# Semaphore declarations and line layout in the attention-range, recurrence and perceptron stages

A Trainium2 kernel in raw Bass, reviewed for correctness before it was run.

## The reference

~~~python
import numpy as np
import jax
import jax.numpy as jnp
def _softmax(x, axis=-1):
    return jax.nn.softmax(x, axis=axis)
def _gelu(x):
    return jax.nn.gelu(x, approximate=True)
def _silu(x):
    return jax.nn.silu(x)
def _sigmoid(x):
    return jax.nn.sigmoid(x)
def _layernorm(x, axis=-1, eps=1e-05):
    m = jnp.mean(x, axis=axis, keepdims=True)
    v = jnp.var(x, axis=axis, keepdims=True)
    return (x - m) / jnp.sqrt(v + eps)
def _scatter_add(tgt, idx, src, axis=0):
    return tgt.at[idx].add(src)
def _segment_sum(src, seg, n):
    return jax.ops.segment_sum(src, seg, n)
kernel_name = 'mk_adj_preln_d4_adj_r2_0ffb12'
def setup_inputs(seed: int=0):
    np.random.seed(seed)
    _w = jnp.asarray
    def _rec_inputs():
        import jax
        import jax.numpy as jnp
        _gk = jax.random.key(seed)
        x = 7.22e-05 + 1 * jax.random.normal(jax.random.fold_in(_gk, 1), (8, 2048, 128), jnp.float32)
        _w = (1.0 + jnp.arange(2048, dtype=jnp.float32)) ** (-0.5)
        _w = _w / _w.mean()
        _pij = jnp.clip(0.0078125 * _w[:, None] * _w[None, :], 0.0, 1.0)
        _a = jax.random.uniform(jax.random.fold_in(_gk, 2), (2048, 2048)) < _pij
        _a = jnp.logical_or(_a, jnp.swapaxes(_a, -1, -2))
        _a = jnp.logical_or(_a, jnp.eye(2048, dtype=bool))
        _af = _a.astype(jnp.float32)
        _af = _af * jax.random.uniform(jax.random.fold_in(_gk, 3), (2048, 2048), jnp.float32, 0.05, 0.119748)
        adj = _af
        return (x, adj)
    x, adj = _rec_inputs()
    def _L0_gnn_setup():
        import jax, jax.numpy as jnp
        import numpy as np
        B, N, F_IN, F_OUT = (8, 2048, 128, 128)
        key = jax.random.key(seed)
        k1, k2, k3 = jax.random.split(key, 3)
        H = jax.random.normal(k1, (B, N, F_IN), dtype=jnp.float32)
        W = jax.random.normal(k2, (F_IN, F_OUT), dtype=jnp.float32) * (1.0 / np.sqrt(F_IN))
        A = jax.random.normal(k3, (N, N), dtype=jnp.float32) * (1.414 * np.sqrt(2.0 / (N + N)))
        return {'H': H, 'W': W, 'A': A}
    _L0_gnn_all = _L0_gnn_setup()
    _L0_gnn_in = {k: v for k, v in _L0_gnn_all.items() if k in ('W',)}
    del _L0_gnn_all
    def _L1_gnn_setup():
        import jax, jax.numpy as jnp
        import numpy as np
        ALPHA = 0.2
        key = jax.random.key(seed)
        k1, k2, k3, k4 = jax.random.split(key, 4)
        B, N, Fin, Fout = (8, 1024, 128, 128)
        h = jax.random.normal(k1, (B, N, Fin), dtype=jnp.float32)
        adj = jax.random.randint(k2, (N, N), 0, 2).astype(jnp.float32)
        adj = jnp.maximum(adj, jnp.eye(N, dtype=jnp.float32))
        def xavier(k, shape, gain=1.414):
            fan_in, fan_out = (shape[0], shape[1])
            a = gain * np.sqrt(6.0 / (fan_in + fan_out))
            return jax.random.uniform(k, shape, dtype=jnp.float32, minval=-a, maxval=a)
        W = xavier(k3, (Fin, Fout))
        a = xavier(k4, (2 * Fout, 1))
        return {'h': h, 'adj_matrix': adj, 'W': W, 'a': a}
    _L1_gnn_all = _L1_gnn_setup()
    _L1_gnn_in = {k: v for k, v in _L1_gnn_all.items() if k in ('W', 'a')}
    del _L1_gnn_all
    def _L2_gnn_setup():
        import jax, jax.numpy as jnp
        import numpy as np
        B, T, D, H = (64, 1024, 128, 128)
        MAX_SKIP = 4
        def _lstm_last(Wih, Whh, bih, bhh, xs):
            N, _, Hd = xs.shape
            bias = bih + bhh
            def step(carry, x_t):
                h, c = carry
                g = x_t @ Wih.T + h @ Whh.T + bias
                i, f, gg, o = jnp.split(g, 4, axis=-1)
                c = jax.nn.sigmoid(f) * c + jax.nn.sigmoid(i) * jnp.tanh(gg)
                h = jax.nn.sigmoid(o) * jnp.tanh(c)
                return ((h, c), None)
            init = (jnp.zeros((N, Hd), xs.dtype), jnp.zeros((N, Hd), xs.dtype))
            (h_last, _), _ = jax.lax.scan(step, init, jnp.swapaxes(xs, 0, 1))
            return h_last
        key = jax.random.key(seed)
        ks = jax.random.split(key, 8)
        s = 0.05
        x = jax.random.normal(ks[0], (B, T, D), jnp.float32)
        adj = jax.random.uniform(ks[1], (T, T), jnp.float32) / T
        Wg0 = jax.random.normal(ks[2], (D, H), jnp.float32) * s
        bg0 = jnp.zeros((H,), jnp.float32)
        Wg1 = jax.random.normal(ks[3], (H, H), jnp.float32) * s
        bg1 = jnp.zeros((H,), jnp.float32)
        Wih = jax.random.normal(ks[4], (MAX_SKIP, 4 * H, H), jnp.float32) * s
        Whh = jax.random.normal(ks[5], (MAX_SKIP, 4 * H, H), jnp.float32) * s
        bih = jax.random.normal(ks[6], (MAX_SKIP, 4 * H), jnp.float32) * s
        bhh = jax.random.normal(ks[7], (MAX_SKIP, 4 * H), jnp.float32) * s
        return dict(x=x, adj=adj, Wg0=Wg0, bg0=bg0, Wg1=Wg1, bg1=bg1, Wih=Wih, Whh=Whh, bih=bih, bhh=bhh)
    _L2_gnn_all = _L2_gnn_setup()
    _L2_gnn_in = {k: v for k, v in _L2_gnn_all.items() if k in ('Wg0', 'bg0', 'Wg1', 'bg1', 'Wih', 'Whh', 'bih', 'bhh')}
    del _L2_gnn_all
    def _L3_gnn_setup():
        import jax, jax.numpy as jnp
        import numpy as np
        EPS = 1e-05
        def _batchnorm(x, gamma, beta):
            mu = jnp.mean(x, axis=0)
            var = jnp.var(x, axis=0)
            return (x - mu) * jax.lax.rsqrt(var + EPS) * gamma + beta
        key = jax.random.key(seed)
        ks = jax.random.split(key, 4)
        b, n, d, h, o = (32, 1024, 128, 256, 128)
        features = jax.random.normal(ks[0], (b, n, d), dtype=jnp.float32)
        A = jax.random.uniform(ks[1], (n, n), dtype=jnp.float32)
        lim1 = float(np.sqrt(6.0 / (d + h)))
        W1 = jax.random.uniform(ks[2], (h, d), minval=-lim1, maxval=lim1, dtype=jnp.float32)
        b1 = jnp.zeros((h,), jnp.float32)
        lim2 = float(np.sqrt(6.0 / (h + o)))
        W2 = jax.random.uniform(ks[3], (o, h), minval=-lim2, maxval=lim2, dtype=jnp.float32)
        b2 = jnp.zeros((o,), jnp.float32)
        g1 = jnp.ones((h,), jnp.float32)
        be1 = jnp.zeros((h,), jnp.float32)
        g2 = jnp.ones((o,), jnp.float32)
        be2 = jnp.zeros((o,), jnp.float32)
        return {'features': features, 'A': A, 'W1': W1, 'b1': b1, 'g1': g1, 'be1': be1, 'W2': W2, 'b2': b2, 'g2': g2, 'be2': be2}
    _L3_gnn_all = _L3_gnn_setup()
    _L3_gnn_in = {k: v for k, v in _L3_gnn_all.items() if k in ('W1', 'b1', 'g1', 'be1', 'W2', 'b2', 'g2', 'be2')}
    del _L3_gnn_all
    return {'x': x, 'adj': adj, 'L0_gnn_W': _L0_gnn_in['W'], 'L1_gnn_W': _L1_gnn_in['W'], 'L1_gnn_a': _L1_gnn_in['a'], 'L2_gnn_Wg0': _L2_gnn_in['Wg0'], 'L2_gnn_bg0': _L2_gnn_in['bg0'], 'L2_gnn_Wg1': _L2_gnn_in['Wg1'], 'L2_gnn_bg1': _L2_gnn_in['bg1'], 'L2_gnn_Wih': _L2_gnn_in['Wih'], 'L2_gnn_Whh': _L2_gnn_in['Whh'], 'L2_gnn_bih': _L2_gnn_in['bih'], 'L2_gnn_bhh': _L2_gnn_in['bhh'], 'L3_gnn_W1': _L3_gnn_in['W1'], 'L3_gnn_b1': _L3_gnn_in['b1'], 'L3_gnn_g1': _L3_gnn_in['g1'], 'L3_gnn_be1': _L3_gnn_in['be1'], 'L3_gnn_W2': _L3_gnn_in['W2'], 'L3_gnn_b2': _L3_gnn_in['b2'], 'L3_gnn_g2': _L3_gnn_in['g2'], 'L3_gnn_be2': _L3_gnn_in['be2']}
def reference(x, adj, L0_gnn_W, L1_gnn_W, L1_gnn_a, L2_gnn_Wg0, L2_gnn_bg0, L2_gnn_Wg1, L2_gnn_bg1, L2_gnn_Wih, L2_gnn_Whh, L2_gnn_bih, L2_gnn_bhh, L3_gnn_W1, L3_gnn_b1, L3_gnn_g1, L3_gnn_be1, L3_gnn_W2, L3_gnn_b2, L3_gnn_g2, L3_gnn_be2):
    import jax
    import jax.numpy as jnp
    def _L0_gnn_ref(H, W, A):
        import jax, jax.numpy as jnp
        import numpy as np
        B, N, F_IN, F_OUT = (8, 2048, 128, 128)
        HW = jnp.einsum('bnf,fo->bno', H, W)
        A_norm = jax.nn.relu((A + A.T) * 0.5)
        D = jnp.sum(A_norm, axis=1)
        D_safe = jnp.where(D > 0, D, 1.0)
        d_inv_sqrt = jnp.where(D > 0, D_safe ** (-0.5), 0.0)
        DAD = d_inv_sqrt[:, None] * A_norm * d_inv_sqrt[None, :]
        L_norm = jnp.eye(N, dtype=H.dtype) - DAD
        out = jnp.einsum('nm,bmo->bno', L_norm, HW)
        return jax.nn.relu(out)
    def _L1_gnn_ref(h, adj_matrix, W, a):
        import jax, jax.numpy as jnp
        import numpy as np
        ALPHA = 0.2
        Fout = W.shape[1]
        Wh = jnp.einsum('bnf,fo->bno', h, W)
        a1, a2 = (a[:Fout, 0], a[Fout:, 0])
        s1 = Wh @ a1
        s2 = Wh @ a2
        e = s1[:, :, None] + s2[:, None, :]
        e = jnp.where(e >= 0, e, ALPHA * e)
        e = jnp.where(adj_matrix[None] == 0, -jnp.inf, e)
        attention = jax.nn.softmax(e, axis=-1)
        h_prime = jnp.einsum('bij,bjo->bio', attention, Wh)
        return h_prime
    def _L2_gnn_ref(x, adj, Wg0, bg0, Wg1, bg1, Wih, Whh, bih, bhh):
        import jax, jax.numpy as jnp
        import numpy as np
        B, T, D, H = (64, 1024, 128, 128)
        MAX_SKIP = 4
        def _lstm_last(Wih, Whh, bih, bhh, xs):
            N, _, Hd = xs.shape
            bias = bih + bhh
            def step(carry, x_t):
                h, c = carry
                g = x_t @ Wih.T + h @ Whh.T + bias
                i, f, gg, o = jnp.split(g, 4, axis=-1)
                c = jax.nn.sigmoid(f) * c + jax.nn.sigmoid(i) * jnp.tanh(gg)
                h = jax.nn.sigmoid(o) * jnp.tanh(c)
                return ((h, c), None)
            init = (jnp.zeros((N, Hd), xs.dtype), jnp.zeros((N, Hd), xs.dtype))
            (h_last, _), _ = jax.lax.scan(step, init, jnp.swapaxes(xs, 0, 1))
            return h_last
        h = jax.nn.relu(jnp.einsum('ts,bsh->bth', adj, x @ Wg0 + bg0))
        h = jax.nn.relu(jnp.einsum('ts,bsh->bth', adj, h @ Wg1 + bg1))
        Bv, Tv, Hd = h.shape
        for p in range(1, MAX_SKIP + 1):
            nw = Tv // p
            wins = h[:, :nw * p, :].reshape(Bv * nw, p, Hd)
            last = _lstm_last(Wih[p - 1], Whh[p - 1], bih[p - 1], bhh[p - 1], wins)
            idx = jnp.arange(nw) * p + (p - 1)
            h = h.at[:, idx, :].set(last.reshape(Bv, nw, Hd))
        return h
    def _L3_gnn_ref(features, A, W1, b1, g1, be1, W2, b2, g2, be2):
        import jax, jax.numpy as jnp
        import numpy as np
        EPS = 1e-05
        def _batchnorm(x, gamma, beta):
            mu = jnp.mean(x, axis=0)
            var = jnp.var(x, axis=0)
            return (x - mu) * jax.lax.rsqrt(var + EPS) * gamma + beta
        b, n, d = features.shape
        A_norm = A + jnp.eye(n, dtype=A.dtype)
        deg = jnp.sum(A_norm, axis=0) + jnp.sum(A_norm, axis=1) - jnp.diagonal(A_norm)
        dinv = jax.lax.rsqrt(deg)
        A_hat = A_norm * dinv[:, None] * dinv[None, :]
        agg = jnp.einsum('nm,bmd->bnd', A_hat, features)
        x = agg.reshape(-1, d)
        h = jax.nn.relu(_batchnorm(x @ W1.T + b1, g1, be1))
        out = h @ W2.T + b2
        out = _batchnorm(out, g2, be2)
        return out.reshape(b, n, -1)
    h = jnp.maximum(_layernorm(x, axis=-1), 0.0)
    x = x + _L0_gnn_ref(h, L0_gnn_W, adj)
    h = jnp.maximum(_layernorm(x, axis=-1), 0.0)
    x = x + _L1_gnn_ref(h, adj, L1_gnn_W, L1_gnn_a)
    h = jnp.maximum(_layernorm(x, axis=-1), 0.0)
    x = x + _L2_gnn_ref(h, adj, L2_gnn_Wg0, L2_gnn_bg0, L2_gnn_Wg1, L2_gnn_bg1, L2_gnn_Wih, L2_gnn_Whh, L2_gnn_bih, L2_gnn_bhh)
    h = jnp.maximum(_layernorm(x, axis=-1), 0.0)
    x = x + _L3_gnn_ref(h, adj, L3_gnn_W1, L3_gnn_b1, L3_gnn_g1, L3_gnn_be1, L3_gnn_W2, L3_gnn_b2, L3_gnn_g2, L3_gnn_be2)
    return x
_drawn_inputs = setup_inputs
def setup_inputs(seed=0):
    import zlib
    import numpy as np
    out = dict(_drawn_inputs(seed))
    spreads = {'L2_gnn_bg0': (0.0, 0.359),
     'L2_gnn_bg1': (0.0, 0.663),
     'L3_gnn_b1': (0.0, 0.8),
     'L3_gnn_g1': (1.0, 0.2),
     'L3_gnn_be1': (0.0, 0.1),
     'L3_gnn_b2': (0.0, 0.8),
     'L3_gnn_g2': (1.0, 0.2),
     'L3_gnn_be2': (0.0, 0.1)}
    factors = {'L2_gnn_Whh': 8.0, 'L2_gnn_bih': 3.064, 'L2_gnn_bhh': 3.108}
    for name, (base, spread) in spreads.items():
        noise = np.random.default_rng([zlib.crc32(name.encode()), seed]).standard_normal(out[name].shape)
        drawn = base * np.exp(spread * noise) if base else spread * noise
        out[name] = jnp.asarray(drawn.astype(out[name].dtype))
    for name, factor in factors.items():
        out[name] = (out[name] * factor).astype(out[name].dtype)
    return out
~~~

## The kernel before

This version passed the check below.

Parts that the change does not touch are left out, as marked.

~~~python
import concourse.bass as bass
from concourse import mybir
from contextlib import ExitStack
F32 = mybir.dt.float32
F32R = mybir.dt.float32r
U8 = mybir.dt.uint8
I32 = mybir.dt.int32
ALU = mybir.AluOpType
ACT = mybir.ActivationFunctionType
AX = mybir.AxisListType
P = 128
B, N, D = 8, 2048, 128
T = N // P
W = B * D
EPS = 1e-5
ALPHA = 0.2
HID = 256
SKIP = 4
HALF = T // 2
SPREAD = 40.0
class Tile:
    def __init__(self, off, i=None):
# ... lines 23 to 58 left out
class Program:
    def __init__(self, nc, ctx):
        self.nc, self.ctx, self.live = nc, ctx, []
    def sem(self, name):
        self.live.append(self.nc.alloc_semaphore(name))
        return self.live[-1]
    def retire(self):
# ... lines 66 to 70 left out
        for sem in self.live:
            self.nc.release_semaphore(sem)
# ... lines 73 to 75 left out
    def sb(self, ctx, name, shape, dt=F32):
        return ctx.enter_context(self.nc.sbuf_tensor(name, shape, dt))
    def ps(self, ctx, name, shape):
        return ctx.enter_context(self.nc.psum_tensor(name, shape, F32))
# ... lines 80 to 132 left out
def prepare(prog, io, keep, x, adj, a_col, wc_t):
# ... lines 134 to 136 left out
    with ExitStack() as ctx:
# ... lines 138 to 145 left out
        with ExitStack() as c1:
            id_set = prog.sem("id_set")
            acol = prog.sb(c1, "acol", [P, 2])
            wct = prog.sb(c1, "wct", [P, D])
            spread = prog.sb(c1, "spread", [P, 2, P])
            pw = prog.ps(c1, "p_wa", [P, 2, D])
            wa_in, wa_spread, wa_summed = (prog.sem(k) for k in ("wa_in", "wa_spread", "wa_summed"))
            block = c1.enter_context(nc.Block())
            @block.tensor
            def _(pe):
                pe.wait_ge(wa_spread, 2)
                for k in range(2):
                    pe.matmul(pw[:, k], spread[:, k], wct[:, :], start=True, stop=True).then_inc(wa_summed, 1)
            @block.sync
            def _(sp):
# ... lines 161 to 174 left out
            def _(dve):
                dve.wait_ge(id_set, 2)
                dve.wait_ge(wa_in, 32)
                for k in range(2):
                    dve.tensor_scalar(spread[:, k], keep["ones"][:, 0:1].to_broadcast([P, P]), acol[:, k:k + 1],
                                      None, ALU.mult).then_inc(wa_spread, 1)
                dve.wait_ge(wa_summed, 2)
                dve.tensor_copy(keep["wa"][:, :, :], pw[:, :, :])
        with ExitStack() as c2:
# ... lines 184 to 189 left out
            small = prog.sb(c2, "small", [P, 4, T])
            pt = prog.ps(c2, "p_pt", [P, 2, HALF, P])
            pst = prog.ps(c2, "p_sum", [P, 512])
            staged = prog.sem("staged")
            turned = prog.sem("turned")
# ... lines 195 to 201 left out
            mask_out = prog.sems("mask_out")
            powered = prog.sem("powered")
            ready = prog.sem("deg_ready")
            rs_turned, rs_copied, rs_out = prog.sem("rs_turned"), prog.sem("rs_copied"), prog.sem("rs_out")
# ... lines 206 to 230 left out
            def _(act):
                def slot(t):
                    if t.within(0, T):
# ... lines 234 to 236 left out
                        act.activation(stage[:, t.par].rearrange("p c j -> p (c j)"), a_sb[:, t.n],
                                       ACT.Copy, accum_out=sums[:, 1, bass.ds(t.n, 1)]).then_inc(staged, 1)
                    if t.within(1, T + 1):
                        u = t - 1
# ... lines 241 to 243 left out
                        for h in range(2):
                            act.wait_ge(turned, u.n * 2 + h + 1)
                            for c in range(HALF):
                                k = h * HALF + c
                                last = act.activation(at[:, u.par, k], pt[:, h, c], ACT.Copy,
                                                      accum_out=part[:, u.par, k:k + 1])
                            last.then_inc(copied, 1)
# ... lines 251 to 256 left out
                act.wait_ge(rs_turned, 1)
                act.activation(keep["rsT"][0:T, :], pst[0:T, 0:P], ACT.Copy).then_inc(rs_copied, 1)
            @block.vector
            def _(dve):
# ... lines 261 to 305 left out
                dve.tensor_tensor(keep["deg3"][:, :], deg, dia, ALU.subtract).then_inc(ready, 1)
                dve.wait_ge(powered, 2)
                dve.tensor_tensor(keep["dinv"][:, :], small[:, 3], positive, ALU.mult).then_inc(ready, 1)
                dve.wait_ge(ready, 10)
                dve.tensor_scalar(keep["ndinv"][:, :], keep["dinv"][:, :], -1.0, None, ALU.mult)
            @block.gpsimd
            def _(pool):
                pool.memset(keep["halves"][:, :], -0.5).then_inc(powered, 1)
                pool.wait_ge(powered, 1)
                ln.pool_setup(pool)
                run_slots(pool, lambda t: ln.pool(pool, t.n, ln_done, t.within(1, T)), T, 2, 2)
                pool.wait_ge(ready, 9)
                pool.tensor_tensor(small[:, 3], small[:, 1], keep["halves"][:, :], ALU.pow).then_inc(powered, 1)
            @block.tensor
            def _(pe):
# ... lines 321 to 332 left out
def product(prog, io, keep, name, adj_d, h_in, weights, kind, x_in_d=None):
# ... lines 334 to 337 left out
    with ExitStack() as ctx:
# ... lines 339 to 349 left out
        wsb = prog.sb(ctx, n_("w"), [P, weights["w"].shape[1]])
        acc = prog.ps(ctx, n_("acc"), [P, 2, W])
        pt = prog.ps(ctx, n_("pt"), [P, B, P])
        po = prog.ps(ctx, n_("po"), [P, B, D])
        ln = LayerNorm(prog, ctx, n_("ln"), B) if uses_x else None
        tmp = prog.sb(ctx, n_("tmp"), [P, B, D]) if kind == "L0" else None
# ... lines 356 to 358 left out
        LAG = 2 if kind == "L0" else 1
        slots = (T + LAG, 2, 2 + LAG)
        w_in = prog.sem(n_("w_in"))
        g_in = prog.sems(n_("g_in"), 4)
        g_high = prog.sem(n_("g_high"))
# ... lines 364 to 397 left out
        def _(sp):
            sp.dma_start(a_raw[:, :, :], adj_d[0]).then_inc(a_in, 16)
            for s in range(T):
# ... lines 401 to 403 left out
                if s == 1:
                    sp.dma_start(wsb[:, :], weights["w"]).then_inc(w_in, 16)
                    if kind == "L2a":
                        sp.dma_start(extra["brow"][:, :], weights["b"].partition_broadcast(P)).then_inc(w_in, 16)
                    if kind == "L2b":
                        sp.dma_start(extra["bcol"][:, :], weights["b"]).then_inc(w_in, 16)
                        sp.dma_start(extra["rsrow"][:, :],
                                     io["rsrow"].rearrange("t j -> (t j)").partition_broadcast(P)).then_inc(w_in, 16)
            def slot(t):
                if t.within(0, T - 1):
# ... lines 414 to 450 left out
        def _(act):
            def split(t):
                if t.within(2, T):
                    act.wait_ge(multiplied, t.n - 1)
                act.wait_ge(a_in, t.n * 16 + 16)
                act.activation(a_hi[:, t.par], a_raw[:, :, :], ACT.Copy).then_inc(a_high, 1)
            split(Tile(0))
            for s in range(T):
                act.wait_ge(g_in[s % 4], 16 * (s // 4 + 1))
                sc = 1.0 if scale is None else scale[:, s:s + 1]
                act.activation(g_hi[:, s], ring[s % 4][:, :, :].rearrange("p b f -> p (b f)"), ACT.Copy,
                               scale=sc).then_inc(g_high, 1)
            def slot(t):
# ... lines 464 to 471 left out
                if t.within(1, T + 1):
                    u = t - 1
                    act.wait_ge(turned, u.n + 1)
                    if u.within(1, T):
                        act.wait_ge(projected, u.n * halves)
                    act.activation(ut[:, :, :], pt[:, :, :], ACT.Copy).then_inc(ut_ready, 1)
            run_slots(act, slot, *slots)
        if uses_x:
# ... lines 480 to 485 left out
        def _(dve):
# ... lines 487 to 495 left out
            for s in range(T):
# ... lines 497 to 500 left out
                else:
                    dve.scalar_tensor_tensor(g_lo[:, s], h2, scale[:, s:s + 1], g_hi[:, s].bitcast(F32),
                                             ALU.mult, ALU.subtract).then_inc(g_low, 1)
            dve.wait_ge(w_in, 16 * n_w)
            def evacuate(u):
                a2 = acc[:, u.par].rearrange("p (b f) -> p b f", f=D)
# ... lines 507 to 576 left out
        def _(pe):
            pe.wait_ge(w_in, 16 * n_w)
            def main(t, s0, s1):
                if s0 == 0:
# ... lines 581 to 612 left out
                    for c in range(2):
                        last = pe.matmul(po[:, 4 * c:4 * c + 4], wsb[:, k * P:(k + 1) * P],
                                         ut[:, 4 * c:4 * c + 4], start=True, stop=True)
                last.then_inc(projected, 1)
            def slot(t):
                pieces = [(0, 5), (5, 11), (11, T)]
                for j, (s0, s1) in enumerate(pieces):
                    if t.within(0, T):
                        main(t, s0, s1)
                    if t.within(1, T + 1):
                        if j == 0:
                            turn(t - 1)
                        elif j - 1 < halves:
                            project(t - 1, j - 1)
            run_slots(pe, slot, *slots)
def attention(prog, io, keep, weights):
    nc = prog.nc
    with ExitStack() as ctx:
        mT = prog.sb(ctx, "c_mT", [P, T, T, P], U8)
        wsb = prog.sb(ctx, "c_w", [P, D])
        bounds = prog.sb(ctx, "c_bounds", [P, 3, B])
        is_wide = prog.sb(ctx, "c_is_wide", [P, 1], I32)
        factors = prog.sb(ctx, "c_factors", [P, 3, B, T])
        w_in, mT_in = prog.sem("c_w_in"), prog.sem("c_mT_in")
        shared = dict(mT=mT, wsb=wsb, bounds=bounds, is_wide=is_wide, factors=factors, mT_in=mT_in, w_in=w_in)
        attention_ranges(prog, io, keep, weights, shared)
        attention_near(prog, io, keep, shared)
        attention_wide(prog, io, keep, shared)
def attention_ranges(prog, io, keep, weights, shared):
    nc = prog.nc
    bounds, factors = shared["bounds"], shared["factors"]
    with ExitStack() as ctx:
        ends = prog.sb(ctx, "g_ends", [P, 2, B])
        ends_T = prog.sb(ctx, "g_ends_T", [2 * B, 1])
        apart = prog.sb(ctx, "g_apart", [2 * B, 2 * B])
        ones = prog.sb(ctx, "g_ones", [2 * B, P])
        s2T = prog.sb(ctx, "g_s2T", [P, P])
        dist = prog.sb(ctx, "g_dist", [P, 2, B, T])
        erow = prog.sb(ctx, "g_erow", [P, 2, B, T])
        wide = prog.sb(ctx, "g_wide", [P, 1])
        ps = prog.ps(ctx, "g_ps", [P, 3, 512])
        names = ("s2_turned", "s2_copied", "ends_own", "ends_turned", "ones_set", "spread", "known", "drawn", "e_ready",
                 "e_turned", "e_copied", "stored")
        s = {k: prog.sem(f"g_{k}") for k in names}
        s1, s2 = keep["s1"], keep["s2"]
        ident = keep["ident"]
        block = ctx.enter_context(nc.Block())
        @block.sync
        def _(sp):
            sp.dma_start(shared["wsb"][:, :], weights).then_inc(shared["w_in"], 16)
            sp.wait_ge(s["s2_copied"], 1)
            sp.dma_start(io["s2row"], s2T[:, :]).then_inc(s["stored"], 16)
            sp.wait_ge(s["e_copied"], 1)
            sp.dma_start(io["erow"], erow[:, 1].rearrange("p b t -> p (b t)")).then_inc(s["stored"], 16)
            sp.wait_ge(s["stored"], 32)
        @block.gpsimd
        def _(pool):
            pool.memset(ones[:, :], 1.0).then_inc(s["ones_set"], 1)
        @block.scalar
        def _(act):
            for t in range(T):
                act.dma_start(shared["mT"][:, t], io["mT"][t]).then_inc(shared["mT_in"], 16)
            act.wait_ge(s["s2_turned"], 1)
            act.activation(s2T[:, :], ps[:, 0, 0:P], ACT.Copy).then_inc(s["s2_copied"], 1)
            act.wait_ge(s["drawn"], 3)
            act.activation(erow[:, 0], dist[:, 0], ACT.Exp).then_inc(s["e_ready"], 1)
            act.activation(factors[:, 0], dist[:, 1], ACT.Exp).then_inc(s["e_ready"], 1)
            act.activation(factors[:, 2], dist[:, 1], ACT.Exp, scale=ALPHA)
            act.wait_ge(s["e_turned"], 1)
            act.activation(erow[:, 1].rearrange("p b t -> p (b t)"), ps[:, 0, 0:P], ACT.Copy).then_inc(s["e_copied"], 1)
        @block.tensor
        def _(pe):
            pe.transpose(ps[:, 0, 0:P], s2[:, :, :].rearrange("p b t -> p (b t)"),
                         ident[:, :]).then_inc(s["s2_turned"], 1)
            pe.wait_ge(s["ends_own"], 3)
            pe.transpose(ps[0:2 * B, 1, 0:P], ends[:, :, :].rearrange("p k b -> p (k b)"),
                         ident[:, :]).then_inc(s["ends_turned"], 1)
            pe.wait_ge(s["ones_set"], 1)
            pe.wait_ge(s["ends_own"], 5)
            pe.matmul(ps[:, 2, 0:2 * B], ones[:, :], apart[:, :], start=True, stop=True).then_inc(s["spread"], 1)
            pe.wait_ge(s["e_ready"], 1)
            pe.wait_ge(s["s2_copied"], 1)
            pe.transpose(ps[:, 0, 0:P], erow[:, 0].rearrange("p b t -> p (b t)"),
                         ident[:, :]).then_inc(s["e_turned"], 1)
        @block.vector
        def _(dve):
            own = s["ends_own"]
            dve.tensor_reduce(ends[:, 0], s2[:, :, :], AX.X, ALU.max).then_inc(own, 1)
            dve.tensor_reduce(ends[:, 1], s2[:, :, :], AX.X, ALU.min).then_inc(own, 1)
            dve.wait_ge(own, 2)
            dve.tensor_scalar(ends[:, 1], ends[:, 1], -1.0, None, ALU.mult).then_inc(own, 1)
            dve.wait_ge(s["ends_turned"], 1)
            dve.tensor_reduce(ends_T[:, :], ps[0:2 * B, 1, 0:P], AX.X, ALU.max).then_inc(own, 1)
            dve.wait_ge(own, 4)
            dve.tensor_scalar(apart[:, :], ident[0:2 * B, 0:2 * B], ends_T[:, 0:1], None, ALU.mult).then_inc(own, 1)
            dve.wait_ge(s["spread"], 1)
            dve.tensor_scalar(bounds[:, 0], ps[:, 2, 0:B], 1.0, None, ALU.mult).then_inc(s["known"], 1)
            dve.tensor_scalar(bounds[:, 1], ps[:, 2, B:2 * B], -1.0, None, ALU.mult).then_inc(s["known"], 1)
            dve.wait_ge(s["known"], 2)
            dve.tensor_tensor(dist[:, 0], s1[:, :, :], over(bounds[:, 0], T), ALU.add).then_inc(s["drawn"], 1)
            dve.tensor_tensor(dist[:, 1], s2[:, :, :], over(bounds[:, 0], T), ALU.subtract).then_inc(s["drawn"], 1)
            dve.wait_ge(s["drawn"], 2)
            dve.tensor_scalar(dist[:, 0], dist[:, 0], 0.0, ALPHA - 1.0, ALU.max, ALU.mult).then_inc(s["drawn"], 1)
            dve.tensor_tensor(bounds[:, 2], bounds[:, 0], bounds[:, 1], ALU.subtract).then_inc(s["known"], 1)
            dve.wait_ge(s["known"], 3)
            dve.tensor_reduce(wide[:, :], bounds[:, 2], AX.X, ALU.max).then_inc(s["known"], 1)
            dve.wait_ge(s["known"], 4)
            dve.tensor_scalar(shared["is_wide"][:, :], wide[:, :], SPREAD, None, ALU.is_gt)
            dve.wait_ge(s["e_ready"], 2)
            dve.tensor_scalar(factors[:, 1], factors[:, 0], -1.0, None, ALU.mult)
def wide_flag(eng, shared):
    return eng.value_load(shared["is_wide"][0:1, 0:1], min_val=0, max_val=1)
def attention_near(prog, io, keep, shared):
    nc = prog.nc
    BANK = 3
    NBANK = -(-T // BANK)
    DEPTH = 4
    QUARTERS, QT = 4, T // 4
    TURN, PROJECT, ADD, COPY = ([k + 2 * q for q in range(QUARTERS)] for k in (1, 2, 4, 4))
    DIVIDE, COLUMNS = 2, 8
    NORMALISE = {13: (0, 6), 14: (6, 11), 15: (11, 16)}
    batch_view = lambda d: d.rearrange("t p b f -> b p t f")
    mT, factors, wsb = shared["mT"], shared["factors"], shared["wsb"]
    with ExitStack() as ctx:
# ... lines 737 to 745 left out
        rec = prog.sb(ctx, "n_rec", [P, NBANK * BANK])
        acc = prog.ps(ctx, "n_acc", [P, NBANK, 512])
        pq = prog.ps(ctx, "n_pq", [P, 2, 512])
        ln = LayerNorm(prog, ctx, "nln", T)
        ident = keep["ident"]
        sem, sems = (lambda s: prog.sem(f"n_{s}")), (lambda s: prog.sems(f"n_{s}"))
        ones_set, cols_set = sem("ones_set"), sem("cols_set")
        h_in, r_in = sems("h_in"), sems("r_in")
        raised, masked, used = sem("raised"), sem("masked"), sem("used")
# ... lines 755 to 762 left out
        def _(sp):
            with sp.If(wide_flag(sp, shared) == 0):
                def inputs(b):
                    if b.within(2, B):
                        sp.wait_ge(raised, b.n * T - T)
                    sp.dma_start(row[:, b.par], io["erow"].rearrange("(b t) j -> b (t j)", b=B)[b.n]
                                 .partition_broadcast(P)).then_inc(r_in[b.par], 16)
                    if b.within(2, B):
# ... lines 771 to 791 left out
        def _(pool):
            with pool.If(wide_flag(pool, shared) == 0):
                ln.pool_setup(pool)
                pool.memset(hb[:, :, :, D:D + 1], 1.0).then_inc(ones_set, 1)
                run_slots(pool, lambda b: ln.pool(pool, b.n, h_done, b.within(1, B)), B, 2, 2)
        @block.scalar
        def _(act):
            with act.If(wide_flag(act, shared) == 0):
                def copy_turned(b, q):
                    act.wait_ge(u_turned, b.n * QUARTERS + q + 1)
                    act.activation(ut[:, :, :], pq[:, 0, :].rearrange("p (c j) -> p c j", j=P),
                                   ACT.Copy).then_inc(ut_ready, 1)
                def normalise(b, blocks):
                    if blocks[0] == 0 and b.within(1, B):
# ... lines 806 to 879 left out
        def _(pe):
            with pe.If(wide_flag(pe, shared) == 0):
                pe.wait_ge(shared["w_in"], 16)
                pe.wait_ge(ones_set, 1)
                def accumulate(b, j):
                    if j == 0:
# ... lines 886 to 917 left out
def attention_wide(prog, io, keep, shared):
    nc = prog.nc
    BANK = 3
    NBANK = -(-T // BANK)
    QUARTERS, QT = 4, T // 4
    TURN, PROJECT, COPY, ADD = ([k + 2 * q for q in range(QUARTERS)] for k in (2, 3, 4, 5))
    MEASURE, NORMALISE, MAXIMA, TURN_ROWS, COPY_ROWS = 12, {13: (0, 6), 14: (6, 11), 15: (11, 16)}, 8, 10, 11
    batch_view = lambda d: d.rearrange("t p b f -> b p t f")
    mT, wsb, bounds = shared["mT"], shared["wsb"], shared["bounds"]
    with ExitStack() as ctx:
# ... lines 928 to 943 left out
        rec = prog.sb(ctx, "c_rec", [P, NBANK * BANK])
        acc = prog.ps(ctx, "c_acc", [P, NBANK, 512])
        pq = prog.ps(ctx, "c_pq", [P, 2, 512])
        ln = LayerNorm(prog, ctx, "cln", T)
        ident = keep["ident"]
        sem, sems = (lambda s: prog.sem(f"c_{s}")), (lambda s: prog.sems(f"c_{s}"))
        ones_set, mrow_set, adj_in = sem("ones_set"), sem("mrow_set"), sems("adj_in")
        h_in, row_in = sems("h_in"), sem("row_in")
        max_own, maxed = sem("max_own"), sem("maxed")
# ... lines 953 to 1003 left out
        def _(pool):
            with pool.If(wide_flag(pool, shared) == 1):
                ln.pool_setup(pool)
                pool.memset(hb[:, :, :, D:D + 1], 1.0).then_inc(ones_set, 1)
                run_slots(pool, lambda b: ln.pool(pool, b.n, h_done, b.within(1, B)), B, 2, 2)
        @block.scalar
        def _(act):
            with act.If(wide_flag(act, shared) == 1):
# ... lines 1012 to 1015 left out
                def copy_rows(b):
                    act.wait_ge(r_turned, b.n + 1)
                    act.activation(rT[:, :], pq[0:2 * T, 0, 0:P], ACT.Copy).then_inc(r_copied, 1)
                def copy_turned(b, q):
                    act.wait_ge(u_turned, b.n * QUARTERS + q + 1)
                    act.activation(ut[:, :, :], pq[:, 0, :].rearrange("p (c j) -> p c j", j=P),
                                   ACT.Copy).then_inc(ut_ready, 1)
                def normalise(b, blocks):
                    if blocks[0] == 0 and b.within(1, B):
# ... lines 1025 to 1129 left out
        def _(pe):
            with pe.If(wide_flag(pe, shared) == 1):
                pe.wait_ge(shared["w_in"], 16)
                pe.wait_ge(ones_set, 1)
                def turn_rows(b):
                    pe.wait_ge(max_own, b.n * 5 + 5)
# ... lines 1136 to 1179 left out
        parts = -(-windows // 512)
        size = -(-windows // parts)
        size += size % 2
        for w0 in range(0, windows, size):
            for q in range(p):
                units.append((p, w0, min(size, windows - w0), q))
    return units
def recurrences(prog, io, keep, weights):
    nc = prog.nc
    units = lstm_units()
    NU = len(units)
    GATES = {True: (2, 0, 3), False: (2, 0, 1, 3)}
    gates = [GATES[q == 0] for _, _, _, q in units]
    before = [sum(len(g) for g in gates[:k]) for k in range(NU + 1)]
    NG = before[NU]
    with ExitStack() as ctx:
        G4 = 4 * D
        w_hi = prog.sb(ctx, "r_w_hi", [P, 2, SKIP, G4], F32R)
        w_lo = prog.sb(ctx, "r_w_lo", [P, 2, SKIP, G4], F32R)
        bias = prog.sb(ctx, "r_bias", [P, 3, SKIP, 4])
        pair = range(2)
        raw = [prog.sb(ctx, f"r_raw{k}", [P, N]) for k in pair]
        raw_hi = [prog.sb(ctx, f"r_raw_hi{k}", [P, N], F32R) for k in pair]
        raw_lo = [prog.sb(ctx, f"r_raw_lo{k}", [P, N], F32R) for k in pair]
        hx = [prog.sb(ctx, f"r_hx{k}", [P, N]) for k in pair]
        hx_hi = [prog.sb(ctx, f"r_hx_hi{k}", [P, N], F32R) for k in pair]
        hx_lo = [prog.sb(ctx, f"r_hx_lo{k}", [P, N], F32R) for k in pair]
        gate = [prog.sb(ctx, f"r_gate{k}", [P, 4, 512]) for k in pair]
        cell = [prog.sb(ctx, f"r_cell{k}", [P, 2, 512]) for k in pair]
        tc = [prog.sb(ctx, f"r_tc{k}", [P, 512]) for k in pair]
        st = [prog.sb(ctx, f"r_st{k}", [P, 512]) for k in pair]
        st_hi = [prog.sb(ctx, f"r_st_hi{k}", [P, 512], F32R) for k in pair]
        st_lo = [prog.sb(ctx, f"r_st_lo{k}", [P, 512], F32R) for k in pair]
        xt = [prog.sb(ctx, f"r_xt{k}", [P, T, D]) for k in pair]
        hn = prog.sb(ctx, "r_hn", [P, T, D])[:, :, :]
        hn_last = raw[0][:, :].rearrange("p (t f) -> p t f", f=D)
        ps = [prog.ps(ctx, f"r_ps{k}", [P, 4, 512]) for k in pair]
        ident = keep["ident"]
        ln = LayerNorm(prog, ctx, "rln", T)
        sem, sems = (lambda s: prog.sem(f"r_{s}")), (lambda s: prog.sems(f"r_{s}"))
        w_in, b_in, w_high, w_split = sem("w_in"), sem("b_in"), sem("w_high"), sem("w_split")
        b_own, b_ready = sem("b_own"), sem("b_ready")
        h_in, raw_high, raw_split = sems("h_in"), sems("raw_high"), sems("raw_split")
        summed, activated = sems("summed"), sems("activated")
        own, cell_ready, squashed = sems("own"), sems("cell_ready"), sems("squashed")
        state, high, low = sems("state"), sems("high"), sems("low")
        x_in, x_out = sems("x_in"), sems("x_out")
        turned, x_done, h_done, h_out, last_out = (sem(s) for s in (
            "turned", "x_done", "h_done", "h_out", "last_out"))
        batch_view = lambda d: d.rearrange("t p b f -> b p t f")
        with ExitStack() as c1:
            block = c1.enter_context(nc.Block())
            @block.sync
            def _(sp):
                for k, name in enumerate(("wih", "whh")):
                    sp.dma_start(hx[k][:, :].rearrange("p (l g) -> p l g", g=G4), weights[name]).then_inc(w_in, 16)
                for k, name in enumerate(("bih", "bhh")):
                    sp.dma_start(bias[:, k], weights[name]).then_inc(b_in, 16)
                for k in pair:
                    sp.dma_start(raw[k][:, :], io["hT"][k]).then_inc(h_in[k], 16)
            @block.scalar
            def _(act):
                act.wait_ge(w_in, 32)
                for k in range(2):
                    act.activation(w_hi[:, k].rearrange("p l g -> p (l g)"), hx[k][:, :], ACT.Copy).then_inc(w_high, 1)
                for k in pair:
                    act.wait_ge(h_in[k], 16)
                    act.activation(raw_hi[k][:, :], raw[k][:, :], ACT.Copy).then_inc(raw_high[k], 1)
            @block.vector
            def _(dve):
                dve.wait_ge(b_in, 32)
                dve.tensor_tensor(bias[:, 2], bias[:, 0], bias[:, 1], ALU.add).then_inc(b_ready, 1)
                for k in range(2):
                    dve.wait_ge(w_high, k + 1)
                    dve.tensor_tensor(w_lo[:, k].rearrange("p l g -> p (l g)"), hx[k][:, :],
                                      w_hi[:, k].rearrange("p l g -> p (l g)").bitcast(F32),
                                      ALU.subtract).then_inc(w_split, 1)
                for k in pair:
                    dve.wait_ge(raw_high[k], 1)
                    dve.tensor_tensor(raw_lo[k][:, :], raw[k][:, :], raw_hi[k][:, :].bitcast(F32),
                                      ALU.subtract).then_inc(raw_split[k], 1)
        block = ctx.enter_context(nc.Block())
        NPAIR = B // 2
        NRAW = sum(u[0] == 1 for u in units)
        SPLIT = {NRAW + 5: 0, NRAW + 12: 1}
        NL = NU - 1
        PARTS = [(t, t + 4) for t in range(0, T, 4)]
        MEASURE = {n: (n // 4, PARTS[n % 4]) for n in range(8)}
        NORMALISE = {**{5 + n: (0, part) for n, part in enumerate(PARTS)},
# ... lines 1269 to 1343 left out
        def _(act):
            def evaluate(i, n, k, late):
                size = units[n][2]
                for j, g in enumerate(gates[n]):
# ... lines 1348 to 1352 left out
                    act.wait_ge(summed[k], i * NG + before[n] + j + 1)
                    act.activation(gate[k][:, g, 0:size], ps[k][:, g, 0:size],
                                   ACT.Tanh if g == 2 else ACT.Sigmoid,
                                   bias=bias[:, 2, units[n][0] - 1, g:g + 1]).then_inc(activated[k], 1)
# ... lines 1357 to 1367 left out
            def split_next(i, k):
                act.wait_ge(h_in[k], i * 16 + 32)
                act.activation(raw_hi[k][:, :], raw[k][:, :], ACT.Copy).then_inc(raw_high[k], 1)
            def slot(i, stream, rest):
                for n in range(NU):
# ... lines 1373 to 1386 left out
        def _(dve):
# ... lines 1388 to 1420 left out
            def add(i, k):
                dve.wait_ge(x_in[k], i * 16 + 16)
                dve.wait_ge(turned, i * 2 + k + 1)
                dve.tensor_tensor(xt[k][:, :, :], ps[k][:, :, :].rearrange("p g (c f) -> p (g c) f", f=D),
                                  xt[k][:, :, :], ALU.add).then_inc(x_done, 1)
            def slot(i, stream, rest):
# ... lines 1427 to 1447 left out
        def _(pe):
            def gates_of(i, n, k):
# ... lines 1450 to 1462 left out
                for g in gates[n]:
                    for m, (w, h) in enumerate(x_parts):
                        last = pe.matmul(ps[k][:, g, 0:size], w[:, 0, p - 1, g * D:(g + 1) * D],
                                         h[k][:, places(n)], start=(m == 0), stop=(q == 0 and m == 2))
                    if q == 0:
                        last.then_inc(summed[k], 1)
                if q:
                    pe.wait_ge(low[k], i * NL + n)
                    for g in gates[n]:
                        for m, (w, h) in enumerate(h_parts):
                            last = pe.matmul(ps[k][:, g, 0:size], w[:, 1, p - 1, g * D:(g + 1) * D],
                                             h[k][:, 0:size], start=False, stop=(m == 2))
                        last.then_inc(summed[k], 1)
            def slot(i, stream, rest):
                if not stream:
                    return
                for n in range(NU):
                    for k in pair:
                        gates_of(i, n, k)
                for k in pair:
                    pe.wait_ge(activated[k], i * NG + NG)
                    pe.wait_ge(state[k], i * NU + NU)
                    for t in range(T):
                        last = pe.transpose(ps[k][:, t // 4, (t % 4) * D:(t % 4 + 1) * D],
                                            hx[k][:, t * P:(t + 1) * P], ident[:, :])
                    last.then_inc(turned, 1)
            pairs(pe, slot, 1)
def perceptron(prog, io, keep, weights, out):
    nc = prog.nc
    with ExitStack() as ctx:
        w2 = prog.sb(ctx, "m_w2", [P, 2, D])
        vec = prog.sb(ctx, "m_vec", [P, 9])
        z = prog.sb(ctx, "m_z", [P, 2, 2, W])
        hid = prog.sb(ctx, "m_hid", [P, 2, 2, W])
        o2 = prog.sb(ctx, "m_o2", [P, T, W])
        bn2 = prog.sb(ctx, "m_bn2", [P, 2 * T, 6])
        mv = prog.sb(ctx, "m_mv", [P, 3, 2])
        var = prog.sb(ctx, "m_var", [P, 3])
        aff = prog.sb(ctx, "m_aff", [P, 3, 4])
        carrier = prog.sb(ctx, "m_carrier", [P, 2])
        y = prog.sb(ctx, "m_y", [P, 2, W])
        x_all = prog.sb(ctx, "m_x_all", [P, T, B, D])
        po = prog.ps(ctx, "m_po", [P, 2, 512])
        pt = prog.ps(ctx, "m_pt", [P, 2, B, D])
        sem, sems = (lambda s: prog.sem(f"m_{s}")), (lambda s: prog.sems(f"m_{s}"))
        w_in, v_in, powered, aff_own, aff_ready = (sem(s) for s in ("w_in", "v_in", "powered", "aff_own", "aff_ready"))
        z_in, x_in, x_out = sems("z_in"), sems("x_in"), sem("x_out")
        h_ready, o_summed, o_read = (sem(s) for s in ("h_ready", "o_summed", "o_read"))
        y_ready, turned, x_done = (sem(s) for s in ("y_ready", "turned", "x_done"))
        out_tiles = out.rearrange("b (t p) f -> t p b f", p=P)
        ident = keep["ident"]
        block = ctx.enter_context(nc.Block())
        @block.sync
        def _(sp):
            sp.dma_start(vec[:, :], weights["vec"]).then_inc(v_in, 16)
            sp.dma_start(w2[:, :, :], weights["w2"]).then_inc(w_in, 16)
            def load(t):
                if t.within(2, T):
                    sp.wait_ge(h_ready, t.n * 2 - 2)
                sp.dma_start(z[:, t.par], io["z1"][t.n]).then_inc(z_in[t.par], 16)
                if t.par == 0:
                    sp.dma_start(x_all[:, t.pair], io["x3"][t.pair]).then_inc(x_in[0], 16)
            run_slots(sp, load, T, 2, 2)
            for t in range(HALF, T):
                sp.dma_start(x_all[:, t], io["x3"][t]).then_inc(x_in[1], 16)
            def store(t):
                sp.wait_ge(x_done, t.n + 1)
                sp.dma_start(out_tiles[t.n], x_all[:, t.n]).then_inc(x_out, 16)
            run_slots(sp, store, T, 2, 2)
            sp.wait_ge(x_out, 16 * T)
        def affine(dve, j, stats, k0):
            step = Chain(dve, aff_own, 6)
            step.step(j)
            step.link(dve.bn_aggr(mv[:, j], stats))
            step.link(dve.tensor_scalar(var[:, j:j + 1], mv[:, j, 1:2], EPS, None, ALU.add))
            step.link(dve.tensor_tensor(aff[:, j, 2:3], mv[:, j, 0:1], vec[:, k0:k0 + 1], ALU.add))
            step.link(dve.tensor_tensor(aff[:, j, 3:4], vec[:, k0:k0 + 1], aff[:, j, 2:3], ALU.subtract))
            dve.wait_ge(powered, j + 1)
            step.link(dve.tensor_tensor(aff[:, j, 0:1], var[:, j:j + 1], vec[:, k0 + 1:k0 + 2], ALU.mult))
            step.link(dve.scalar_tensor_tensor(aff[:, j, 1:2], aff[:, j, 0:1], aff[:, j, 3:4],
                                               vec[:, k0 + 2:k0 + 3], ALU.mult, ALU.add))
        @block.gpsimd
        def _(pool):
            half = keep["halves"]
            for j in range(3):
                pool.wait_ge(aff_own, 6 * j + 2)
                pool.tensor_tensor(var[:, j:j + 1], var[:, j:j + 1], half[:, 0:1], ALU.pow).then_inc(powered, 1)
        @block.scalar
        def _(act):
            act.wait_ge(aff_own, 12)
            def hidden(t):
                for k in range(2):
# ... lines 1555 to 1560 left out
            def final(t):
                if t.within(2, T):
                    act.wait_ge(turned, t.n - 1)
                    act.activation(carrier[:, t.par:t.par + 1], keep["ones"][:, 0:1], ACT.Copy)
                if t.i is None and t.off == 0:
                    act.wait_ge(aff_own, 18)
                act.activation(y[:, t.par], o2[:, t.n], ACT.Identity, bias=aff[:, 2, 1:2],
                               scale=aff[:, 2, 0:1]).then_inc(y_ready, 1)
            run_slots(act, final, T, 2, 2)
        @block.vector
        def _(dve):
            dve.wait_ge(v_in, 16)
            for k in range(2):
                affine(dve, k, keep["bn1"][:, k].rearrange("p c s -> p (c s)"), 3 * k)
# ... lines 1575 to 1590 left out
        def _(pe):
            pe.wait_ge(w_in, 16)
            def multiply(t):
                for c in range(2):
# ... lines 1595 to 1610 left out
def network(nc, x, adj, w0, wa, wcT, wc, wg0, bg0, wg1, bg1, wih, whh, bih, bhh, w1, w2, vec, out):
    with ExitStack() as ctx:
        prog = Program(nc, ctx)
        io = {"adj": adj}
        for name in ("h0", "x1", "h1", "x2", "h2", "h2b", "x3", "h3"):
            io[name] = nc.dram_tensor(name, [T, P, B, D], F32).ap()
        for name in ("adjT", "anorm"):
            io[name] = nc.dram_tensor(name, [T, P, T, P], F32).ap()
        io["mT"] = nc.dram_tensor("mT", [T, P, T, P], U8).ap()
        io["hT"] = nc.dram_tensor("hT", [B, P, N], F32).ap()
        io["z1"] = nc.dram_tensor("z1", [T, P, 2, W], F32).ap()
        io["rsrow"] = nc.dram_tensor("rsrow", [T, P], F32).ap()
        io["s2row"] = nc.dram_tensor("s2row", [B * T, P], F32).ap()
        io["erow"] = nc.dram_tensor("erow", [B * T, P], F32).ap()
        io["rrow"] = nc.dram_tensor("rrow", [2 * T, P], F32).ap()
# ... lines 1626 to 1638 left out
def kernel(**inputs):
# ... lines 1640 to 1665 left out
    args = {k: nc.dram_tensor(f"in_{k}_dram", v.shape, mybir.dt.from_np(v.dtype), kind="ExternalInput").ap()
            for k, v in lay.items()}
    out = nc.dram_tensor("out_0_dram", (B, N, D), F32, kind="ExternalOutput").ap()
# ... lines 1669 to 1672 left out
~~~

## The change

The edit tidies three stages of the network. It drops two semaphore handles that no instruction is meant to use, one in `recurrences` and one in `perceptron`. It also rewraps two long lines in `attention_ranges`: the tuple of semaphore names and the copy of the transposed exponent row. The instruction streams, buffers and waits are meant to stay the same.

~~~diff
--- before.py
+++ after.py
@@ -650,10 +650,10 @@
         dist = prog.sb(ctx, "g_dist", [P, 2, B, T])
         erow = prog.sb(ctx, "g_erow", [P, 2, B, T])
         wide = prog.sb(ctx, "g_wide", [P, 1])
         ps = prog.ps(ctx, "g_ps", [P, 3, 512])
-        names = ("s2_turned", "s2_copied", "ends_own", "ends_turned", "ones_set", "spread", "known", "drawn", "e_ready",
-                 "e_turned", "e_copied", "stored")
+        names = ("s2_turned", "s2_copied", "ends_own", "ends_turned", "ones_set", "spread", "known", "drawn",
+                 "e_ready", "e_turned", "e_copied", "stored")
         s = {k: prog.sem(f"g_{k}") for k in names}
         s1, s2 = keep["s1"], keep["s2"]
         ident = keep["ident"]
         block = ctx.enter_context(nc.Block())
@@ -678,9 +678,10 @@
             act.activation(erow[:, 0], dist[:, 0], ACT.Exp).then_inc(s["e_ready"], 1)
             act.activation(factors[:, 0], dist[:, 1], ACT.Exp).then_inc(s["e_ready"], 1)
             act.activation(factors[:, 2], dist[:, 1], ACT.Exp, scale=ALPHA)
             act.wait_ge(s["e_turned"], 1)
-            act.activation(erow[:, 1].rearrange("p b t -> p (b t)"), ps[:, 0, 0:P], ACT.Copy).then_inc(s["e_copied"], 1)
+            act.activation(erow[:, 1].rearrange("p b t -> p (b t)"), ps[:, 0, 0:P],
+                           ACT.Copy).then_inc(s["e_copied"], 1)
         @block.tensor
         def _(pe):
             pe.transpose(ps[:, 0, 0:P], s2[:, :, :].rearrange("p b t -> p (b t)"),
                          ident[:, :]).then_inc(s["s2_turned"], 1)
@@ -1217,9 +1218,9 @@
         ident = keep["ident"]
         ln = LayerNorm(prog, ctx, "rln", T)
         sem, sems = (lambda s: prog.sem(f"r_{s}")), (lambda s: prog.sems(f"r_{s}"))
         w_in, b_in, w_high, w_split = sem("w_in"), sem("b_in"), sem("w_high"), sem("w_split")
-        b_own, b_ready = sem("b_own"), sem("b_ready")
+        b_ready = sem("b_ready")
         h_in, raw_high, raw_split = sems("h_in"), sems("raw_high"), sems("raw_split")
         summed, activated = sems("summed"), sems("activated")
         own, cell_ready, squashed = sems("own"), sems("cell_ready"), sems("squashed")
         state, high, low = sems("state"), sems("high"), sems("low")
@@ -1504,9 +1505,9 @@
         x_all = prog.sb(ctx, "m_x_all", [P, T, B, D])
         po = prog.ps(ctx, "m_po", [P, 2, 512])
         pt = prog.ps(ctx, "m_pt", [P, 2, B, D])
         sem, sems = (lambda s: prog.sem(f"m_{s}")), (lambda s: prog.sems(f"m_{s}"))
-        w_in, v_in, powered, aff_own, aff_ready = (sem(s) for s in ("w_in", "v_in", "powered", "aff_own", "aff_ready"))
+        w_in, v_in, powered, aff_own = (sem(s) for s in ("w_in", "v_in", "powered", "aff_own"))
         z_in, x_in, x_out = sems("z_in"), sems("x_in"), sem("x_out")
         h_ready, o_summed, o_read = (sem(s) for s in ("h_ready", "o_summed", "o_read"))
         y_ready, turned, x_done = (sem(s) for s in ("y_ready", "turned", "x_done"))
         out_tiles = out.rearrange("b (t p) f -> t p b f", p=P)
~~~

## The check

The check is the build for the chip, then a run in the instruction-level simulator with its race detector on. The run must end, and the outputs must be finite and agree with the reference within bounds. The ways it can end:

A. it passes
B. a data race: two accesses to the same memory (SBUF, PSUM or DRAM) that nothing orders, a PSUM bank conflict among them
C. a semaphore race: a wait that different increments can meet, or an increment or clear that is not ordered with a wait and can change what the wait sees
D. deadlock or hang: instructions wait on each other for ever, whether the build finds the cycle, the simulator stops, or the run times out
E. NaN or inf turns up in an output or on the way
F. wrong values: finite, but they differ from the reference by more than the check allows
G. a read of memory that was never written or still holds another tile's data, or an access out of bounds
H. the build refuses the kernel: no space, an operand or instruction that the hardware rules do not allow, or a check of the builder such as low-precision accumulation
I. the chip stops the program with an error

## The review, before the run

**What reaches the machine.** Four places change.
- The `names` tuple in `attention_ranges` is wrapped differently. It still holds the same twelve strings in the same order, with a comma after `"drawn"`, so no two strings are joined by accident.
- The `erow[:, 1]` activation is split after `ps[:, 0, 0:P],`. Operands, `ACT.Copy` and `.then_inc(s["e_copied"], 1)` are the same.
- `b_own` and `aff_ready` are no longer allocated.

**Unpacking.** `b_ready = sem("b_ready")` binds the single handle that the lambda returns. The perceptron line now has four targets and four strings, `w_in, v_in, powered, aff_own`, in matching order.

**Uses of the dropped names (least trust).** A use in a part not shown would raise a NameError while the block bodies are traced, so the question is whether the protocols need these names.
- `b_own`: the bias work is one instruction, `bias[:, 2] = bias[:, 0] + bias[:, 1]`, behind `dve.wait_ge(b_in, 32)` (two DMAs of 16). It signals `b_ready`. There is no second DVE step on the bias that needs a self-wait. The gate activations that read `bias[:, 2, ...]` sit in the later block. The DVE self-ordering of the main loop has its own pair, `own`.
- `aff_ready`: `affine` makes `Chain(dve, aff_own, 6)` and has exactly six links: aggregate, add EPS, two vector operations, multiply, and the final multiply-add. Three calls give 6, 12 and 18. The pool waits for `6 * j + 2`, that is 2, 8 and 14, which is the EPS add of each call. It then raises `powered` to j + 1, which DVE awaits before link five. ScalarE waits for 12 before the hidden layer and 18 before `final`. Every visible consumer of `aff` is already ordered by `aff_own`, so `aff_ready` has no role left.

**Semaphore numbering.** Allocating one fewer in each of two stages may move the physical numbers of later semaphores. `sem` appends each handle to `self.live`, and `retire` walks that list to release them. Both follow the list, so a shorter list stays consistent. The body of `retire` that precedes the release is not shown. A clear over a numeric range could in principle depend on numbering, but the prior version already reuses numbers across stages with different counts. Demand on the semaphores only falls.

**`attention_ranges`, retraced because its lines moved.**
- PSUM bank 0 of `ps` takes the s2 transpose. ScalarE copies it out and raises `s2_copied`. PE waits for `s2_copied` ≥ 1 and `e_ready` ≥ 1 before the second transpose into the same bank. ScalarE reads that after `e_turned` ≥ 1. Safe.
- `ends_own` rises by two reductions, a negation, a reduction and the diagonal, to 5. PE waits for 3 and 5; DVE waits for 2 and 4. Safe.
- `known` reaches 4 and `drawn` reaches 3, matching the waits. The third `drawn` increment is the in-place scale of `dist[:, 0]`, which follows a wait for 2.
- `e_ready` reaches 2. DVE waits for 2 before reading `factors[:, 0]`.
- SP stores `erow[:, 1]` after `e_copied` ≥ 1 and waits for `stored` ≥ 32, which is two DMAs. Safe.

**Recurrence setup.** `w_in` is 32 from two DMAs, `w_high` rises to k + 1 before each low part, and each `h_in[k]` gets 16 before its high part. None of it refers to `b_own`.

**Memory, shapes, dtypes, numerics.** No tensor is added, resized or moved, no access pattern changes, and no arithmetic changes. SBUF and PSUM occupancy, initialisation and results are those of the version that passed. No wait or increment shown is removed, so no cross-engine edge is lost.

The remaining doubt is a leftover use of either name in unseen lines, or an effect of numbering on the clear in `retire`.

Chances: A 94%, B 0.5%, C 1%, D 0.7%, E 0.2%, F 0.4%, G 0.2%, H 2.8%, I 0.2%.

Forecast: A.

## The result

The version passed the check.

## Which parts matter

Each of these was run through the same check:

- the change without its part at lines 682 to 682 (from `act.activation(erow[:, 1].rearrange("p b t -> p (b t)"), ps[:, 0, 0:P]`) of the kernel before: passed the check
- the change without its part at lines 1221 to 1221 (from `b_own, b_ready = sem("b_own"), sem("b_ready")`) of the kernel before: passed the check
- the change without its part at lines 1508 to 1508 (from `w_in, v_in, powered, aff_own, aff_ready = (sem(s) for s in ("w_in", "v`) of the kernel before: passed the check

## Why

**No printed instruction was changed in the three stages.** The diff rewraps two statements and stops allocating two semaphores. No wait, increment, buffer or operand in the printed code differs, so the orders that held before still hold. The full change passed. It also passed with each of three parts left out in turn: the rewrapped activation, the `b_own` line and the `aff_ready` line. So the version passes with either allocation put back alone, and the rest of the change does not need any one of these three parts to pass.

**The dropped names.** A leftover use of `b_own` or `aff_ready` would be a Python NameError while the block bodies are traced, so the build would stop. The pass excludes such a use on the traced path. The protocols show why neither is needed.
- In `recurrences` the bias is made by one instruction, `dve.tensor_tensor(bias[:, 2], bias[:, 0], bias[:, 1], ALU.add).then_inc(b_ready, 1)`. It stands behind `dve.wait_ge(b_in, 32)`, and two DMAs of 16 make 32. With no second Vector step on the bias there, a self-wait has nothing to order.
- In `perceptron`, `affine` counts through `Chain(dve, aff_own, 6)` and has six `step.link` calls. Three calls, the third of them in lines left out, reach 6, 12 and 18 at one increment a link. The pool waits for `6 * j + 2`, which is 2, 8 and 14, the add of `EPS` in each call. Its `.then_inc(powered, 1)` meets `dve.wait_ge(powered, j + 1)` before the fifth link. ScalarE waits for 12 and later 18.

**The unpacking.** `w_in, v_in, powered, aff_own` has four targets and the generator yields four handles. Dropping the target but leaving `"aff_ready"` in the strings would give five values for four names, a Python error at trace time (not run). On the other line, `b_ready = sem("b_ready")` is a plain assignment; a tuple target left on its left side would make Python unpack one handle into two names (not run).

**The wrapped tuple.** The comma after `"drawn"` now ends a line. Without it Python joins the string with `"e_ready"` on the next line, and `s["drawn"]` and `s["e_ready"]` become missing keys (not run). With it there are twelve strings, as before.

**The wrapped activation.** `ACT.Copy).then_inc(s["e_copied"], 1)` keeps its increment. SP stores `s2row` and then reaches `sp.wait_ge(s["e_copied"], 1)`. The ScalarE copy is the only printed instruction that raises it. Had the rewrap lost the increment, SP would wait there for ever, short of the `erow` store and of its `stored` ≥ 32 (not run).

PSUM bank 0 is reused safely around that copy. PE waits for `s2_copied` ≥ 1 before the second transpose, and ScalarE waits for `e_turned` ≥ 1 before reading it.

**Semaphore allocation.** `recurrences` and `perceptron` each ask for one semaphore fewer. `sem` appends each handle to `self.live`, and the release loop walks that list. If the numbers of later semaphores moved, the pass and the two runs with one allocation restored show no harm from it.

**What the evidence does not settle.** The runs do not show whether any physical number changed. The tuple rewrap was never left out on its own, though it was present in every listed run of the change and all of them passed.

## On a chip

The change alters no printed instruction, so apart from semaphore numbers and the unprinted part of `retire` it adds no new question for a chip beyond those of the version before; that rests on the code. The DMA skill page says that only the full increment means the data has landed, and the printed waits `stored` ≥ 32, `b_in` ≥ 32 and `w_in` ≥ 32 ask for the full total of their two DMAs. No chip run is shown.

## The review in hindsight

The forecast was right. The deciding step was to ask whether each protocol needs the dropped name, and to count it out: one bias instruction behind `b_in`, and "Three calls give 6, 12 and 18" against the pool's 2, 8 and 14. It paired this with the plain Python checks, four targets with four strings and the comma after `"drawn"`. Those are places where an edit of this kind can break a build.

One sentence claims more than the printed code carries: "the prior version already reuses numbers across stages with different counts". The code shows handles being released, but no printed line shows which numbers are handed out next. The argument from `self.live` covers the release without it. For a clear in the unprinted part of `retire`, the evidence is that the full change and the runs with one allocation restored passed. The review rightly kept the largest share of its remaining chance, 2.8 of 6 points, on a build refusal.

## What to carry to other kernels

When a change deletes a semaphore handle, check that no instruction uses the name, and count the increments and waits of the semaphores that stay, to see that every reader is still ordered without it. When it rewraps a tuple of strings or a chained call, check the comma at the line end, the match of targets to values, and that each `.then_inc` is still attached to its instruction. Check too that allocation and release follow the same list, since an allocation dropped in the middle may move later numbers.
